# A change to a kernel

A Trainium2 kernel in raw Bass. Each change is traced through the code before it is run; then its result is given, and at the end why.

## The inputs

From the reference program:

~~~python
kernel_name = 'mk_conv_preact_d2_conv_nchw256_r2_f67811'
~~~

The reference program's inputs, by name, type and shape:

~~~text
x: float32 [2, 128, 128, 128]
L0_conv_qkv_w: float32 [384, 128]
L0_conv_qkv_b: float32 [384]
L0_conv_proj_w: float32 [128, 128]
L0_conv_proj_b: float32 [128]
L0_conv_bias_table: float32 [961, 8]
L1_conv_value_proj_w: float32 [128, 128]
L1_conv_value_proj_b: float32 [128]
L1_conv_offset_mask_w: float32 [216, 128]
L1_conv_offset_mask_b: float32 [216]
L1_conv_output_proj_w: float32 [128, 128]
L1_conv_output_proj_b: float32 [128]
~~~

## The kernel

This version passes the check below. Parts that the changes do not touch are left out, as marked.

~~~python
from contextlib import ExitStack
import concourse.bass as bass
from concourse import mybir
ALU = mybir.AluOpType
ACT = mybir.ActivationFunctionType
AX = mybir.AxisListType
F32 = mybir.dt.float32
BF16 = mybir.dt.bfloat16
I32 = mybir.dt.int32
U32 = mybir.dt.uint32
U16 = mybir.dt.uint16
B, C, H, W = 2, 128, 128, 128
PIX = H * W
P = 128
# ... lines 15 to 40 left out
G = 8
CG = C // G
OM = 3 * K2 * G
KG = K2 * G
TAPS = KS + 2
PAD = TAPS // 2
# ... lines 47 to 49 left out
YP = H + 2 * PAD
COLS = 4
GROUPS = W // COLS
LAG = 1
RES_LAG = 2
HALVES = COLS // 2
# ... lines 56 to 59 left out
INFO = 4
LEAD = 7
RING_O = 8
EPOCH = 4
EPOCHS = GROUPS // EPOCH
RING_E = 2
KI = COLS * KG
KE = EPOCH * KI
BLOCK = 16
LINES = EPOCH * COLS
HALF_UP = float(3 << 22)
PAIR = C + CG
# ... lines 72 to 77 stand in the diff
class Spot:
    def __init__(self, q, half, epoch, place):
        self.q, self.half, self.epoch, self.place = q, half, epoch, place
    def on(self, d):
        to = self.place + d
# ... lines 83 to 86 left out
    def has(self, d):
        return not isinstance(self.q, int) or 0 <= self.q + d < GROUPS
def ends_epoch(s, d):
    return (s.place + d) % EPOCH == EPOCH - 1
def first_spot(q):
    return Spot(q, q // 2, q // EPOCH, q % RING_O)
# ... lines 93 to 109 left out
def group_scales(nc, dve, moments, gst, gv, scale, shift, step, s0, part, p0, root, r0):
    nc.vector.tensor_copy(gst[:], moments).then_inc(step, 1)
    dve.wait_ge(step, count(s0 + 1))
    nc.vector.tensor_tensor(gv[:, 3:4], gst[:, 0:1], gst[:, 0:1], ALU.mult).then_inc(step, 1)
    dve.wait_ge(step, count(s0 + 2))
    nc.vector.tensor_tensor(gv[:, 2:3], gst[:, 1:2], gv[:, 3:4], ALU.subtract).then_inc(step, 1)
    dve.wait_ge(step, count(s0 + 3))
    nc.vector.tensor_scalar(gv[:, 0:1], gv[:, 2:3], GN_EPS, None, ALU.add).then_inc(part, 1)
    dve.wait_ge(root, count(r0 + 1))
    dve.wait_ge(part, count(p0 + 1))
    nc.vector.reciprocal(gv[:, 2:3], gv[:, 1:2]).then_inc(step, 1)
    dve.wait_ge(step, count(s0 + 4))
    nc.vector.tensor_tensor(gv[:, 3:4], gv[:, 2:3], gv[:, 2:3], ALU.mult).then_inc(step, 1)
    dve.wait_ge(step, count(s0 + 5))
    nc.vector.tensor_tensor(gv[:, 3:4], gv[:, 3:4], gv[:, 0:1], ALU.mult).then_inc(step, 1)
    dve.wait_ge(step, count(s0 + 6))
    nc.vector.tensor_scalar(gv[:, 3:4], gv[:, 3:4], -0.5, 1.5, ALU.mult, ALU.add).then_inc(step, 1)
    dve.wait_ge(step, count(s0 + 7))
    nc.vector.tensor_tensor(scale, gv[:, 2:3], gv[:, 3:4], ALU.mult).then_inc(step, 1)
    dve.wait_ge(step, count(s0 + 8))
    nc.vector.tensor_tensor(gv[:, 3:4], gst[:, 0:1], scale, ALU.mult).then_inc(step, 1)
    dve.wait_ge(step, count(s0 + 9))
    nc.vector.tensor_scalar(shift, gv[:, 3:4], -1.0, None, ALU.mult).then_inc(part, 1)
def sample_info(nc, pool, table, scratch, done):
    same, col = [0, KS], [1, KS]
    for i, (pattern, base, mult) in enumerate((([col, same, [0, G]], -1, 0), ([same, col, [0, G]], -1, 1),
                                               ([same, same, [1, G]], (PAD * YP + PAD) * G, 0),
                                               ([same, same, [1, G]], 0, G))):
        nc.gpsimd.iota(scratch[:, i, :], pattern=pattern, base=base, channel_multiplier=mult).then_inc(done, 1)
    pool.wait_ge(done, count(INFO))
    nc.gpsimd.tensor_copy(table.rearrange("p j i -> p i j"), scratch[:]).then_inc(done, 1)
    pool.wait_ge(done, count(INFO + 1))
    nc.gpsimd.tensor_scalar(table[:, :, 0:2], table[:, :, 0:2], -0.5, None, ALU.add).then_inc(done, 1)
class Fixed:
    def __init__(self, nc, ctx):
        def sb(name, shape, dt=F32):
            return ctx.enter_context(nc.sbuf_tensor(name, shape, dt))
# ... lines 147 to 161 left out
        self.far_at = sb("far_at", [P, RING_E, 2, 9], I32)
        self.pix_at = sb("pix_at", [P, 1])
        self.line_at = sb("line_at", [P, 1])
        self.row_at = sb("row_at", [P, 1])
        self.first_at = sb("first_at", [P, EPOCHS, 2])
        self.sum_at = sb("sum_at", [P, B * EPOCHS])
def fixed_tiles(nc, pool, fixed, scratch, consts):
# ... lines 169 to 172 left out
    nc.gpsimd.memset(fixed.far_at[:].rearrange("p e i n -> p (e i n)"), 0).then_inc(consts, 1)
# ... lines 174 to 182 left out
    pix, line, index = fixed.pix_at[:], fixed.line_at[:], fixed.row_at[:]
# ... lines 184 to 225 left out
def attention(nc, x, w_qkv, b_qkv, bv_row, rel_rev, attended, rel_rows, parts_dram, info_out, far_sums, vals, fixed, late_weights,
              b_om):
    with ExitStack() as ctx:
        def sb(name, shape, dt=F32):
            return ctx.enter_context(nc.sbuf_tensor(name, shape, dt))
        counted = []
        def sem(name):
            counted.append(ctx.enter_context(nc.semaphore(name)))
            return counted[-1]
# ... lines 235 to 263 left out
        on = sb("on", [P, 4, 2, C])
# ... lines 265 to 324 left out
        pool_passed = sem("pool_passed")
# ... lines 326 to 500 left out
        def _(pe):
# ... lines 502 to 535 left out
            def turn(p, n):
# ... lines 537 to 680 left out
        def _(dve):
# ... lines 682 to 727 left out
            def norm(win, w, par, k):
# ... lines 729 to 734 left out
                for half in range(2):
                    nc.vector.tensor_tensor(on[:, 2 * par + w, half, :].rearrange("p (h c) -> p h c", h=NH),
                                            x_view[:, half, :, 0:HD],
                                            rsum[:, half * NH:(half + 1) * NH].unsqueeze(2)
                                            .to_broadcast([P, NH, HD]), ALU.mult).then_inc(norm_done, 1)
# ... lines 740 to 777 left out
def deformable(nc, x, attended, fixed, vals, off_out, key_out, info_out, far_sums, out):
    with ExitStack() as ctx:
        def sb(name, shape, dt=F32):
            return ctx.enter_context(nc.sbuf_tensor(name, shape, dt))
        counted = []
        def sem(name):
            counted.append(ctx.enter_context(nc.semaphore(name)))
            return counted[-1]
# ... lines 786 to 788 left out
        keytab, far_at, row_at, first_at, sum_at = fixed.keytab, fixed.far_at, fixed.row_at, fixed.first_at, fixed.sum_at
# ... lines 790 to 800 left out
        off = sb("off", [P, RING_O, COLS, KG, 3])
        hat = sb("hat", [P, 3, COLS, 2 * KG])
        size = sb("size", [P, COLS, 2 * KG])
        reach = sb("reach", [P, COLS, KG])
# ... lines 805 to 808 left out
        far = sb("far", [P, RING_E, 8])
        at8 = sb("at8", [P, 8])
        least = sb("least", [P, RING_E])
# ... lines 812 to 842 stand in the diff
        key_left = sb("key_left", [1, KI], I32)
        om_ps = ctx.enter_context(nc.psum_tensor("om_ps", [P, 2, 512], F32))
        sum_ps = ctx.enter_context(nc.psum_tensor("sum_ps", [P, 2, COLS * H], F32))
        wt_ps = ctx.enter_context(nc.psum_tensor("wt_ps", [P, HALVES, 512], F32))
# ... lines 847 to 854 left out
        x1_ready = sem("x1_ready")
        g_step = sem("g_step")
        g_sum = sem("g_sum")
# ... lines 858 to 864 stand in the diff
        v_in = [sem("v_in0"), sem("v_in1")]
        xn_ready = sem("dxn_ready")
        om_done = sem("om_done")
        off_ready = sem("off_ready")
        dist_ready = sem("dist_ready")
        det_step = sem("det_step")
# ... lines 871 to 874 left out
        key_ready = sem("key_ready")
# ... lines 876 to 879 left out
        cnt_ready = sem("cnt_ready")
# ... lines 881 to 885 left out
        far_done = sem("far_done")
# ... lines 887 to 892 left out
        sp_passed = sem("d_sp_passed")
        pool_passed = sem("d_pool_passed")
        dve_passed = sem("d_dve_passed")
        act_passed = sem("d_act_passed")
        far_step = ctx.enter_context(nc.semaphore("far_step"))
        gathered = ctx.enter_context(nc.semaphore("gathered"))
# ... lines 899 to 904 stand in the diff
        X_IN = 4
        lines = x1[:].rearrange("p (y x) -> p y x", x=W)
        NA = H // COLS
        LOADS = ((W + AHEAD_V + 1) // 2, (W + AHEAD_V) // 2)
# ... lines 909 to 931 left out
        def _(sp):
            start_counts(sp, counted)
            sp.sem_inc(off_stored, 16 * RING_O)
            for b in range(B):
# ... lines 936 to 940 left out
                def load_lines(image, a):
                    n, earlier = a % X_IN, image * (NA // X_IN) + a // X_IN
                    sp.wait_ge(x_in[n], count(16 * earlier))
                    sp.dma_start(x1[:, a * (COLS * W):(a + 1) * (COLS * W)],
                                 at(x, image * (C * PIX) + a * (COLS * W), [[PIX, P], [1, COLS * W]])).then_inc(x_in[n], 16)
                def store_lines(s):
# ... lines 947 to 949 left out
                    sp.wait_ge(stored[s.place % 2], count(16 * (b * (GROUPS // 2) + s.half)))
                    if not isinstance(s.q, int):
                        sp.sem_inc(sp_passed, 1)
                    sp.dma_start(at(out, b * (C * PIX) + s.q * (COLS * W), [[PIX, P], [1, COLS * W]]),
                                 x1[:, bass.ds(s.q * (COLS * W), COLS * W)]) \
                      .then_inc(stored[s.place % 2], 16)
                def next_lines(s):
                    sp.wait_ge(stored[s.place % 2], count(16 * (b * (GROUPS // 2) + s.half + 1)))
# ... lines 958 to 983 left out
                def store_offsets(s):
# ... lines 985 to 987 left out
                    sp.wait_ge(far_done, count(b * EPOCHS + s.epoch + 1))
                    sp.sem_inc(sp_passed, 1)
                    sp.wait_ge(off_stored, count(16 * (n + RING_O)))
                    sp.dma_start(at(off_out[s.epoch_slot()], s.place % EPOCH * (COLS * W * KG * 3),
                                    [[KG * 3, P], [W * KG * 3, COLS], [1, KG * 3]]),
# ... lines 993 to 999 stand in the diff
                    if not isinstance(s.q, int):
                        sp.sem_inc(sp_passed, 1)
                    sp.dma_start(at(key_out[s.epoch_slot()], s.place % EPOCH * (COLS * W * KG), [[KG, P], [W * KG, COLS], [1, KG]]),
                                 found[:, par]).then_inc(found_out[par], 16)
                def load_keys(s):
                    n = b * EPOCHS + s.epoch
                    for par in range(2):
                        sp.wait_ge(found_out[par], count(16 * (b * (GROUPS // 2) + EPOCH // 2 * (s.epoch + 1))))
                        if not isinstance(s.q, int):
                            sp.sem_inc(sp_passed, 1)
                    sp.wait_ge(far_done, count(n + 1))
# ... lines 1011 to 1017 left out
                def load_far(s):
                    par = s.place % 2
                    sp.wait_ge(far_done, count(b * EPOCHS + s.epoch + 1 + RING_E))
# ... lines 1021 to 1026 left out
                def store_values(v, slot, turn):
                    sp.wait_ge(vrow_ready, count(b * GROUPS + v + 2))
                    sp.dma_start(at(vals, ((PAD + v * COLS) * YP + PAD) * C,
                                    [[C, P], [YP * C, COLS], [1, C]]), vrow[:, slot]).then_inc(vrow_out[slot], 16)
# ... lines 1031 to 1036 left out
                    if isinstance(v, int) and V_FIRST - ATTS <= v < V_FIRST:
                        n = v - V_FIRST + ATTS
                        if n == 0:
                            for first in range(2):
                                sp.wait_ge(vrow_out[first], count(b * (4 * GROUPS) + 16))
                        load_column(n, n, b * LOADS[n % 2] + n // 2)
                each_step(sp, store_values)
                for slot in range(VROWS):
                    sp.wait_ge(vrow_out[slot], count((b + 1) * (4 * GROUPS)))
# ... lines 1046 to 1048 left out
                def columns(s):
                    for r in range(COLS):
                        n = COLS * s.q + r
                        sp.wait_ge(prod_ready, count(2 * (b * W + n)))
# ... lines 1053 to 1068 left out
                if b + 1 < B:
                    sp.wait_ge(prod_ready, count(2 * (b + 1) * W))
                    for a in range(ATTS):
                        sp.dma_start(att[:, a], at(attended, ((b + 1) * NA + a) * (COLS * W * C),
                                                   [[C, P], [W * C, COLS], [1, C]])).then_inc(att_in[a], 16)
                for q in range(GROUPS - RES_LAG - 1, GROUPS):
                    store_lines(first_spot(q))
                if b + 1 < B:
                    for q in range(GROUPS - RES_LAG - 2, GROUPS):
                        next_lines(first_spot(q))
            for par in range(2):
                sp.wait_ge(stored[par], count(16 * B * (GROUPS // 2)))
# ... lines 1081 to 1086 stand in the diff
                        pool.wait_ge(x_in[n], count(16 * (b * (NA // X_IN) + i + 1)))
                        pool.sem_inc(pool_passed, 1)
                        rows = lines[:, bass.ds((X_IN * i + n) * COLS, COLS), :]
                        nc.gpsimd.tensor_tensor(rows, rows, bproj_sb[:].unsqueeze(1).to_broadcast([P, COLS, W]),
                                                ALU.add).then_inc(b_added, 1)
                pool.wait_ge(g_sq, count(2 * b + 2))
                pool.sem_inc(pool_passed, 1)
                def normalise(v):
# ... lines 1095 to 1110 stand in the diff
                    ins.then_inc(far_step, 1)
                def settle():
                    pool.wait_ge(far_step, steps[0])
                def then(ins):
                    step(ins)
                    settle()
                def restart():
                    steps[0] = 0
                    pool.sem_clear(far_step)
                def gather(dst, src, index, signal, offset=0):
                    pool.indirect_dma_start(out=dst, out_offset=None, in_=src,
                                            in_offset=bass.IndirectOffsetOnAxis(ap=index.bitcast(U32), axis=0),
                                            element_offset=offset).then_inc(signal, 16)
                table = vals.rearrange("x y (g c) -> (x y g) c", c=CG)
# ... lines 1125 to 1167 stand in the diff
                        restart()
                        then(nc.gpsimd.tensor_copy(some_keys[:], keys[:, slot, bass.ds(u * KI, KI)]))
                        then(nc.gpsimd.tensor_scalar(rest[:], some_keys[:], least[:, slot:slot + 1], None, ALU.is_lt))
                        then(nc.gpsimd.tensor_tensor(some_keys[:], some_keys[:], rest[:], ALU.mult))
                        then(nc.gpsimd.tensor_reduce(key_sum[:], some_keys[:], AX.C, ALU.add))
                        then(nc.gpsimd.tensor_copy(key_left[:], key_sum[:]))
                        with pool.Fori(0, KI) as j:
                            left = pool.value_load(key_left[0:1, bass.ds(j, 1)], min_val=0, max_val=P * KE)
# ... lines 1176 to 1215 stand in the diff
            pe.sem_inc(v_done, 1)
            pe.sem_inc(sum_done, 2 * 2)
            pe.sem_inc(t_done, RING_F)
            with pe.Fori(0, B) as b:
                with pe.Fori(0, NA // ATTS) as i:
                    for place in range(ATTS):
                        a = b * NA + ATTS * i + place
                        pe.wait_ge(att_in[place], count(16 * (b * (NA // ATTS) + i + 1)))
# ... lines 1224 to 1230 left out
                def offsets(q, src):
                    n = b * GROUPS + q
                    if not isinstance(q, int) or q >= AHEAD_OFF:
                        pe.wait_ge(xn_ready, count(b * (GROUPS - AHEAD_OFF) + q - AHEAD_OFF + 1))
# ... lines 1235 to 1241 left out
                    mm.then_inc(om_done, 1)
                def weights(q, half):
                    n = b * GROUPS + q
                    pe.wait_ge(tt_ready, count(n + 1))
                    if not isinstance(q, int) or q > 0:
                        pe.wait_ge(prod_ready, count(2 * (b * W + COLS * q + 2 * half + 2 - COLS)))
                    nc.tensor.matmul(wt_ps[:, half, 0:2 * TAP_W], bom_ones[:], no_col[:].to_broadcast([P, 2 * TAP_W]),
                                     start=True, stop=False)
                    acc = wt_ps[:, half, 0:2 * TAP_W].rearrange("p (r a k) -> p r a k", r=2, a=TAPS)
                    for jx in range(3):
                        for jy in range(3):
                            mm = nc.tensor.matmul(acc[:, :, jx:jx + KS, jy * G:(jy + KS) * G], ident[:],
                                                  tt[:, jx, jy, 2 * half:2 * half + 2].rearrange(
                                                      "p r (a k) -> p r a k", a=KS),
                                                  start=False, stop=(jx + jy == 4))
                    mm.then_inc(wt_ready, 1)
# ... lines 1258 to 1275 left out
                def turn(s):
# ... lines 1277 to 1282 left out
                def project(s):
                    n = b * GROUPS + s.q
                    pe.wait_ge(ssum_ready, count(n + 2))
                    pe.wait_ge(res_ready, count(n))
                    nc.tensor.matmul(out_ps[:], wout_sb[:], ssum[:, s.place % RING_S], start=True, stop=True) \
# ... lines 1288 to 1294 stand in the diff
                    taps(s.q, par, 1)
                    if s.has(LEAD - 1) and ends_epoch(s, LEAD - 1):
                        count_far(s.on(LEAD - 1).epoch)
                    if s.has(1):
                        weights(s.on(1).q, 0)
                    taps(s.q, par, 2)
                    if s.has(-LAG):
                        turn(s.on(-LAG))
                    if s.has(LEAD + 1):
                        offsets(s.on(LEAD + 1).q, xn[:, (s.place + LEAD + 1) % 2])
# ... lines 1305 to 1314 stand in the diff
                                              start=True, stop=True)
                    mm.then_inc(v_done, 1)
                    if isinstance(v, int):
                        if v < AHEAD_OFF:
                            offsets(v, xv[:, slot])
# ... lines 1320 to 1326 stand in the diff
                for q in range(GROUPS - 2 * LAG, GROUPS):
                    project(first_spot(q))
        @block.scalar
        def _(act):
            act.sem_inc(ssum_ready, 1)
            with act.Fori(0, B) as b:
# ... lines 1333 to 1335 left out
                def normalise(q, par, older):
                    act.wait_ge(om_done, count(older))
# ... lines 1338 to 1345 left out
                def read_offsets(s):
                    n = b * GROUPS + s.q
                    act.wait_ge(om_done, count(n + 1))
                    act.wait_ge(off_stored, count(16 * (n + 1)))
                    act.sem_inc(act_passed, 1)
# ... lines 1351 to 1357 stand in the diff
                    if 0 in steps:
                        act.wait_ge(tt_ready, count(n))
                    for j in [j for j in steps if j < 3]:
                        nc.scalar.activation(xy(hat[:, j]), xy_off(s), ACT.Abs,
# ... lines 1362 to 1366 left out
                def read_sums(q, place):
# ... lines 1368 to 1371 left out
                    nc.scalar.copy(ssum[:, place], sum_ps[:, place % 2]).then_inc(ssum_ready, 1)
                def group(s):
                    if s.has(LEAD):
                        read_offsets(s.on(LEAD))
                    if s.has(LEAD + 1):
                        normalise(s.on(LEAD + 1).q, (s.place + LEAD + 1) % 2, b * GROUPS + s.q + LEAD)
                    if s.has(2):
                        hats(s.on(2))
# ... lines 1380 to 1386 stand in the diff
                                act.wait_ge(om_done, count(b * GROUPS + AHEAD_OFF))
                            elif v - XVS < AHEAD_OFF:
                                act.wait_ge(om_done, count(b * GROUPS + v - XVS + 1))
                        src = lines[:, v * COLS:(v + 1) * COLS, :] if isinstance(v, int) else \
                            lines[:, bass.ds(v * COLS, COLS), :]
                        nc.scalar.activation(xv[:, slot], src, ACT.Identity, bias=gn[:, 1:2],
                                             scale=gn[:, 0:1]).then_inc(vn_ready[0], 1)
# ... lines 1394 to 1405 left out
        def _(dve):
# ... lines 1407 to 1409 left out
            with dve.Fori(0, B) as b:
                with dve.Fori(0, NA // 2) as i:
                    for par in range(2):
# ... lines 1413 to 1417 left out
                        nc.vector.tensor_tensor(rows, sum_ps[:, par], rows, ALU.add).then_inc(a_read, 1)
# ... lines 1419 to 1426 left out
                nc.vector.scalar_tensor_tensor(out=ex[:, 1:2], in0=mv[:, 0:1], scalar=mv[:, 0:1], in1=mv[:, 1:2],
                                               op0=ALU.mult, op1=ALU.add).then_inc(g_step, 1)
# ... lines 1429 to 1431 left out
                def find_far(s):
                    n = b * GROUPS + s.q
                    u, par = s.place % EPOCH, s.place % 2
# ... lines 1435 to 1444 stand in the diff
                        op0=ALU.is_gt, op1=ALU.mult).then_inc(det_step, 1)
                def flags(s):
                    n, slot = b * EPOCHS + s.epoch, s.epoch_slot()
# ... lines 1448 to 1453 left out
                    nc.vector.tensor_scalar(far[:, slot], top[:], 0.5, None, ALU.is_gt).then_inc(key_ready, 1)
                    nc.vector.tensor_copy(least[:, slot:slot + 1], top[:, 7:8]).then_inc(key_ready, 1)
                    nc.vector.tensor_scalar(at8[:], top[:], 1.0, 1.0, ALU.max, ALU.subtract).then_inc(key_ready, 1)
                    dve.wait_ge(key_ready, count(5 * n + 3))
                    nc.vector.tensor_copy(far_at[:, slot, 0, 0:8], at8[:]).then_inc(key_ready, 1)
                    nc.vector.tensor_scalar(far_at[:, slot, 1, 0:8], at8[:], row_at[:, 0:1], None, ALU.add) \
                      .then_inc(key_ready, 1)
                def read_counts(s):
# ... lines 1462 to 1465 left out
                    nc.vector.tensor_reduce(total[:], some[:], AX.X, ALU.add).then_inc(cnt_step, 1)
                    dve.wait_ge(cnt_step, count(2 * n + 2))
                    dve.wait_ge(key_ready, count(5 * n + 5))
                    nc.vector.tensor_copy(rounds[:, slot:slot + 1], total[:]).then_inc(cnt_ready, 1)
                def tap_terms(s):
# ... lines 1471 to 1478 stand in the diff
                    for jx in range(3):
                        ins = nc.vector.tensor_tensor(tt[:, jx], hat[:, jx, :, 0:KG].unsqueeze(1)
                                                      .to_broadcast([P, 3, COLS, KG]), my[:], ALU.mult)
                    ins.then_inc(tt_ready, 1)
                def products(q, par, r):
# ... lines 1484 to 1488 left out
                    held = tap_pieces(par if r >= 2 else 1 - par, (r + 2) % COLS)[0][1]
                    for piece, (first, last) in enumerate(tap_pieces(par, r)):
                        dve.wait_ge(sum_done, count(2 * n + (1 if last <= held else 2)))
                        at, wide = (slot + first) % RING, last - first
                        nc.vector.tensor_tensor(
# ... lines 1494 to 1496 left out
                            .unsqueeze(2).to_broadcast([P, wide * TAPS * G, CG]), ALU.mult).then_inc(prod_ready, 1)
                def result(q):
# ... lines 1499 to 1502 left out
                    nc.vector.scalar_tensor_tensor(out=dst, in0=out_ps[:].rearrange("p (r y) -> p r y", y=H),
                                                   scalar=bout_sb[:, 0:1], in1=dst, op0=ALU.add,
                                                   op1=ALU.add).then_inc(res_ready, 1)
                def group(s):
                    par = s.place % 2
                    ended = s.has(LEAD - 1) and ends_epoch(s, LEAD - 1)
                    products(s.q, par, 0)
                    if ended:
                        flags(s.on(LEAD - 1))
# ... lines 1512 to 1518 stand in the diff
                        read_counts(s.on(LEAD - 1))
                    if s.has(-RES_LAG):
                        result(s.on(-RES_LAG).q)
                    products(s.q, par, 3)
                def value(v, slot, turn):
                    if isinstance(v, int) and 0 <= v - 2 < LEAD:
                        find_far(first_spot(v - 2))
                    dve.wait_ge(v_done, count(b * GROUPS + v + 2))
                    dve.wait_ge(vrow_out[slot], count(b * (4 * GROUPS) + 16 * turn))
                    nc.vector.tensor_tensor(vrow[:, slot], sum_ps[:, slot % 2].rearrange("p (r c) -> p r c", c=C),
# ... lines 1529 to 1541 stand in the diff
def program(nc, x, w_qkv, b_qkv, bv, rel, w_proj, b_proj, w_value, b_value, w_om, b_om, w_out, b_out, out):
    attended = nc.dram_tensor("attended", (B, H, W, C), F32, kind="Internal").ap()
    rel_rows = nc.dram_tensor("rel_rows", (WS, NH * REL * WS), F32, kind="Internal").ap()
    parts_dram = nc.dram_tensor("parts_dram", (2, P, 3 * 2 * 2 * NT), BF16, kind="Internal").ap()
    vals = nc.dram_tensor("vals", (XP, YP, C), F32, kind="Internal").ap()
    off_out = [nc.dram_tensor(f"off_out{n}", (P * KE, 3), F32, kind="Internal").ap() for n in range(RING_E)]
    key_out = [nc.dram_tensor(f"key_out{n}", (P * KE,), F32, kind="Internal").ap() for n in range(RING_E)]
    info_out = nc.dram_tensor("info_out", (KE, INFO), F32, kind="Internal").ap()
# ... lines 1550 to 1559 left out
def kernel(x, L0_conv_qkv_w, L0_conv_qkv_b, L0_conv_proj_w, L0_conv_proj_b, L0_conv_bias_table,
# ... lines 1561 to 1587 left out
    ins = {n: nc.dram_tensor(n, a.shape, F32, kind="ExternalInput").ap() for n, a in arrays.items()}
# ... lines 1589 to 1592 left out
~~~

## The check

Each version is built for the chip and then run in the instruction-level simulator with its race detector on. The run must end, and the outputs must be finite and agree with the reference within bounds. A version can fail by a data race, a semaphore race, a deadlock, NaN or inf, wrong values, a read of memory that it has not written, or a refusal by the build. The simulator fills memory that was never written with NaN and refuses most reads of bytes that still belong to an earlier tile. The race detector takes semaphore waits and drains, with what follows from them, as order. Queue order serves between TensorE's matmuls and transposes, except in the row-tile case below; on another engine it does not order a compute instruction's write after an earlier compute instruction's read, whatever the distance. It also counts as data races, when nothing orders them, two engines on one PSUM bank and 32-partition quadrant, reads included; two matmuls from different row tiles of one tiling mode into one bank and quadrant; and two Pool instructions in which different Q7 cores both read or both write the same 16 partitions, the cores being counted from each operand's start partition. A wait on an engine's compute instruction covers its earlier compute instructions. Most reads of SBUF or PSUM bytes last written under another tensor's name are refused, padding included.

## Change 1, to the kernel above

~~~diff
--- before.py
+++ after.py
@@ -72,6 +72,8 @@
 VROWS = 4
 XVS = 4
 V_FIRST, V_LAST = 12, 24
+V_ACT = V_FIRST // 2 + GROUPS - V_FIRST
+ROUNDS = 8
 AHEAD_OFF = LEAD + 1
 def count(n):
     return max(n, 0) + 1 if isinstance(n, int) else n + 1
@@ -812,31 +814,36 @@
         some = sb("some", [1, 8])
         total = sb("total", [1, 1])
         rounds = sb("rounds", [1, RING_E], I32)
-        mf = sb("mf", [P, RING_O, COLS, KG])
         my = sb("my", [P, 3, COLS, KG])
         tt = sb("tt", [P, 3, 3, COLS, KG])
         prod = sb("prod", [P, 2, TAPS, TAPS * C])
         ssum = sb("ssum", [P, RING_S, COLS * H])
         fsum = sb("fsum", [P, RING_F, COLS, C])
         xv = prod[:, 0].rearrange("p t c -> p (t c)")[:, 0:XVS * COLS * H].rearrange("p (s r y) -> p s r y", s=XVS, r=COLS)
-        pos = sb("pos", [P, 2], I32)
         is_far = sb("is_far", [P, 1])
-        o_sel = sb("o_sel", [P, 3])
-        i_sel = sb("i_sel", [P, INFO])
-        loc = sb("loc", [P, 2])
-        low = sb("low", [P, 2])
-        side = sb("side", [P, 3, 2])
+        rest_at = sb("rest_at", [P, 2], I32)
+        rest_atf = sb("rest_atf", [P, 1])
+        o_sel = sb("o_sel", [P, ROUNDS, 3])
+        i_sel = sb("i_sel", [P, ROUNDS, INFO])
+        loc = sb("loc", [P, ROUNDS, 2])
+        low = sb("low", [P, ROUNDS, 2])
+        centre = sb("centre", [P, ROUNDS, 2])
+        side = sb("side", [P, 3, ROUNDS, 2])
+        edge = sb("edge", [P, 2, ROUNDS, 2])
         first_e = sb("first_e", [P, 2])
         sum_e = sb("sum_e", [P, 1])
-        wm = sb("wm", [P, 1])
-        wy = sb("wy", [P, 2])
-        w4 = sb("w4", [P, 2, 2])
-        idxf = sb("idxf", [P, 1])
-        idx = sb("idx", [P, 1], I32)
+        wm = sb("wm", [P, ROUNDS])
+        wy = sb("wy", [P, ROUNDS, 2])
+        w4 = sb("w4", [P, ROUNDS, 2, 2])
+        held = sb("held", [P, ROUNDS, 2, 2])
+        idxf = sb("idxf", [P, 2, ROUNDS])
+        idx = sb("idx", [P, ROUNDS + 1], I32)
+        sidx = sb("sidx", [P, ROUNDS], I32)
+        idx1 = sb("idx1", [P, 1], I32)
+        sidx1 = sb("sidx1", [P, 1], I32)
         gath = sb("gath", [P, 2, PAIR])
         gsum = sb("gsum", [P, 2, 2, CG])
         gval = sb("gval", [P, CG])
-        sidx = sb("sidx", [P, 1], I32)
         some_keys = sb("some_keys", [P, KI])
         rest = sb("d_rest", [P, KI])
         key_sum = sb("key_sum", [1, KI])
@@ -858,7 +865,6 @@
         g_root = sem("g_root")
         g_sq = sem("g_sq")
         vn_ready = [sem("vn_ready0"), sem("vn_ready1")]
-        vn_late = sem("vn_late")
         v_done = sem("dv_done")
         vrow_ready = sem("vrow_ready")
         vrow_out = [sem(f"vrow_out{n}") for n in range(VROWS)]
@@ -899,6 +905,7 @@
         fetched = ctx.enter_context(nc.semaphore("fetched"))
         scattered = ctx.enter_context(nc.semaphore("scattered"))
         off_stored = sem("off_stored")
+        no_index = sem("no_index")
         block = ctx.enter_context(nc.Block())
         x_chan = x.rearrange("b c h w -> b c (h w)")
         out_chan = out.rearrange("b c h w -> b c (h w)")
@@ -993,7 +1000,7 @@
                                  off[:, s.place].rearrange("p r k t -> p r (k t)")).then_inc(off_stored, 16)
                 def store_found(s):
                     n, par = b * GROUPS + s.q, s.place % 2
-                    sp.wait_ge(det_step, count(3 * n + 3))
+                    sp.wait_ge(det_step, count(2 * n + 2))
                     if not isinstance(s.q, int):
                         sp.sem_inc(sp_passed, 1)
                     sp.wait_ge(found_out[par], count(16 * (b * (GROUPS // 2) + s.half)))
@@ -1081,6 +1088,8 @@
         @block.gpsimd
         def _(pool):
             pool.sem_inc(far_done, RING_E)
+            nc.gpsimd.memset(idx[:], 0).then_inc(no_index, 1)
+            pool.wait_ge(no_index, count(1))
             with pool.Fori(0, B) as b:
                 with pool.Fori(0, NA // X_IN) as i:
                     for n in range(X_IN):
@@ -1095,16 +1104,12 @@
                     if v >= XVS:
                         pool.wait_ge(v_done, count(b * GROUPS + v - XVS + 2))
                         pool.sem_inc(pool_passed, 1)
-                        if v - XVS < AHEAD_OFF:
-                            pool.wait_ge(om_done, count(b * GROUPS + v - XVS + 1))
-                            pool.sem_inc(pool_passed, 1)
+                        pool.wait_ge(om_done, count(b * GROUPS + v - XVS + 1))
+                        pool.sem_inc(pool_passed, 1)
                     nc.gpsimd.tensor_scalar(xv[:, v % XVS], lines[:, v * COLS:(v + 1) * COLS, :], gn[:, 0:1], gn[:, 1:2],
-                                            ALU.mult, ALU.add).then_inc(vn_ready[1] if v < V_LAST else vn_late, 1)
-                for v in (*range(1, V_LAST, 2), *range(V_LAST, GROUPS)):
+                                            ALU.mult, ALU.add).then_inc(vn_ready[1], 1)
+                for v in range(1, V_FIRST, 2):
                     normalise(v)
-                for slot in range(VROWS):
-                    pool.wait_ge(vrow_out[slot], count((b + 1) * (4 * GROUPS)))
-                    pool.sem_inc(pool_passed, 1)
                 steps, off_now = [0], [None]
                 def step(ins):
                     steps[0] += 1
@@ -1125,43 +1130,62 @@
                 def clear(s):
                     pool.dma_reset(range(s.num, s.num + 1))
                     pool.sem_clear(s)
-                def look_up():
-                    gather(i_sel[:], info_out, pos[:, 0:1], fetched)
-                    gather(o_sel[:], off_now[0], pos[:, 1:2], fetched)
+                def look_up(t, info_at, off_at):
+                    gather(i_sel[:, t, :], info_out, info_at, fetched)
+                    gather(o_sel[:, t, :], off_now[0], off_at, fetched)
                 def epoch_base(e):
                     step(nc.gpsimd.tensor_copy(first_e[:].unsqueeze(1), first_at[:, bass.ds(e, 1), :]))
                     then(nc.gpsimd.tensor_copy(sum_e[:], sum_at[:, bass.ds(b * EPOCHS + e, 1)]))
-                def far_round(flagged, look_ahead):
-                    pool.wait_ge(fetched, 32)
-                    clear(fetched)
-                    step(nc.gpsimd.tensor_tensor(wm[:], o_sel[:, 2:3], flagged, ALU.mult))
-                    then(nc.gpsimd.tensor_tensor(loc[:], o_sel[:, 0:2], i_sel[:, 0:2], ALU.add))
-                    then(nc.gpsimd.tensor_tensor(loc[:], loc[:], first_e[:], ALU.add))
-                    then(nc.gpsimd.tensor_scalar(loc[:], loc[:], -1.5, W - 0.5, ALU.max, ALU.min))
-                    then(nc.gpsimd.tensor_scalar(low[:], loc[:], HALF_UP, HALF_UP, ALU.add, ALU.subtract))
-                    then(nc.gpsimd.tensor_scalar(idxf[:], low[:, 0:1], float(YP * G), i_sel[:, 2:3], ALU.mult, ALU.add))
-                    then(nc.gpsimd.tensor_scalar(idx[:], low[:, 1:2], float(G), idxf[:, 0:1], ALU.mult, ALU.add))
+                def corner_weights(n, flagged):
+                    step(nc.gpsimd.tensor_tensor(wm[:, 0:n], o_sel[:, 0:n, 2], flagged, ALU.mult))
+                    step(nc.gpsimd.tensor_scalar(sidx[:, 0:n], i_sel[:, 0:n, 3], sum_e[:, 0:1], None, ALU.add))
+                    then(nc.gpsimd.tensor_tensor(centre[:, 0:n], i_sel[:, 0:n, 0:2],
+                                                 first_e[:].unsqueeze(1).to_broadcast([P, n, 2]), ALU.add))
+                    then(nc.gpsimd.tensor_tensor(loc[:, 0:n], o_sel[:, 0:n, 0:2], centre[:, 0:n], ALU.add))
+                    then(nc.gpsimd.tensor_scalar(loc[:, 0:n], loc[:, 0:n], -1.5, W - 0.5, ALU.max, ALU.min))
+                    then(nc.gpsimd.tensor_scalar(low[:, 0:n], loc[:, 0:n], HALF_UP, HALF_UP, ALU.add, ALU.subtract))
+                    step(nc.gpsimd.tensor_scalar(idxf[:, 0, 0:n], low[:, 0:n, 0], float(YP * G), None, ALU.mult))
+                    step(nc.gpsimd.tensor_scalar(idxf[:, 1, 0:n], low[:, 0:n, 1], float(G), None, ALU.mult))
+                    step(nc.gpsimd.tensor_tensor(side[:, 2, 0:n], loc[:, 0:n], low[:, 0:n], ALU.subtract))
+                    then(nc.gpsimd.tensor_tensor(centre[:, 0:n], low[:, 0:n], centre[:, 0:n], ALU.subtract))
+                    step(nc.gpsimd.tensor_tensor(idxf[:, 0, 0:n], idxf[:, 0, 0:n], idxf[:, 1, 0:n], ALU.add))
+                    step(nc.gpsimd.tensor_scalar(side[:, 1, 0:n], side[:, 2, 0:n], 0.5, None, ALU.add))
+                    step(nc.gpsimd.tensor_scalar(side[:, 0, 0:n], side[:, 2, 0:n], -1.0, 0.5, ALU.mult, ALU.add))
+                    step(nc.gpsimd.tensor_scalar(edge[:, 0, 0:n], centre[:, 0:n], -0.5, None, ALU.add))
+                    then(nc.gpsimd.tensor_scalar(edge[:, 1, 0:n], centre[:, 0:n], 0.5, None, ALU.add))
+                    step(nc.gpsimd.tensor_tensor(idxf[:, 1, 0:n], idxf[:, 0, 0:n], i_sel[:, 0:n, 2], ALU.add))
+                    step(nc.gpsimd.tensor_tensor(wy[:, 0:n].rearrange("p n d -> p d n"),
+                                                 side[:, 0:2, 0:n, 1],
+                                                 wm[:, 0:n].unsqueeze(1).to_broadcast([P, 2, n]), ALU.mult))
+                    then(nc.gpsimd.tensor_tensor(edge[:, :, 0:n], edge[:, :, 0:n], edge[:, :, 0:n], ALU.mult))
+                    step(nc.gpsimd.tensor_copy(idx[:, 0:n], idxf[:, 1, 0:n]))
+                    then(nc.gpsimd.tensor_scalar(edge[:, :, 0:n], edge[:, :, 0:n], 1.5625, None, ALU.is_lt))
+                    for c in range(2):
+                        step(nc.gpsimd.tensor_tensor(w4[:, 0:n, c], side[:, c, 0:n, 0].unsqueeze(2).to_broadcast([P, n, 2]),
+                                                     wy[:, 0:n], ALU.mult))
+                        step(nc.gpsimd.tensor_tensor(held[:, 0:n, c].rearrange("p n d -> p d n"), edge[:, :, 0:n, 1],
+                                                     edge[:, c, 0:n, 0].unsqueeze(1).to_broadcast([P, 2, n]), ALU.mult))
+                    settle()
+                    then(nc.gpsimd.tensor_scalar(held[:, 0:n], held[:, 0:n], -1.0, 1.0, ALU.mult, ALU.add))
+                    then(nc.gpsimd.tensor_tensor(w4[:, 0:n], w4[:, 0:n], held[:, 0:n], ALU.mult))
+                def gather_corners(index):
+                    then(nc.gpsimd.tensor_copy(idx1[:], index))
                     for dx in range(2):
-                        gather(gath[:, dx, :], table, idx[:], gathered, dx * YP * C)
-                    then(nc.gpsimd.tensor_tensor(side[:, 2], loc[:], low[:], ALU.subtract))
-                    step(nc.gpsimd.tensor_scalar(side[:, 1], side[:, 2], 0.5, None, ALU.add))
-                    then(nc.gpsimd.tensor_scalar(side[:, 0], side[:, 2], -1.0, 0.5, ALU.mult, ALU.add))
-                    then(nc.gpsimd.tensor_scalar(wy[:], side[:, 0:2, 1], wm[:, 0:1], None, ALU.mult))
-                    then(nc.gpsimd.tensor_tensor(w4[:], side[:, 0:2, 0].unsqueeze(2).to_broadcast([P, 2, 2]),
-                                                 wy[:].unsqueeze(1).to_broadcast([P, 2, 2]), ALU.mult))
-                    pool.wait_ge(scattered, 16)
-                    clear(scattered)
-                    then(nc.gpsimd.tensor_scalar(sidx[:], i_sel[:, 3:4], sum_e[:, 0:1], None, ALU.add))
-                    look_ahead()
+                        gather(gath[:, dx, :], table, idx1[:], gathered, dx * YP * C)
+                def far_round(weights, place, look_ahead):
                     pool.wait_ge(gathered, 32)
                     clear(gathered)
                     corners = bass.AP(gath[:].tensor, gath[:].offset, [gath[:].ap[0], [PAIR, 2], [C, 2], [1, CG]])
-                    then(nc.gpsimd.tensor_tensor(gsum[:], corners, w4[:].unsqueeze(3).to_broadcast([P, 2, 2, CG]),
+                    then(nc.gpsimd.tensor_tensor(gsum[:], corners, weights.unsqueeze(3).to_broadcast([P, 2, 2, CG]),
                                                  ALU.mult))
+                    look_ahead()
                     then(nc.gpsimd.tensor_tensor(gsum[:, 0], gsum[:, 0], gsum[:, 1], ALU.add))
+                    pool.wait_ge(scattered, 16)
+                    clear(scattered)
+                    step(nc.gpsimd.tensor_copy(sidx1[:], place))
                     then(nc.gpsimd.tensor_tensor(gval[:], gsum[:, 0, 0], gsum[:, 0, 1], ALU.add))
                     pool.indirect_dma_start(out=far_sums,
-                                            out_offset=bass.IndirectOffsetOnAxis(ap=sidx[:].bitcast(U32), axis=0),
+                                            out_offset=bass.IndirectOffsetOnAxis(ap=sidx1[:].bitcast(U32), axis=0),
                                             in_=gval[:], in_offset=None, compute_op=ALU.add).then_inc(scattered, 16)
                 def far_rest(e, slot):
                     with pool.Fori(0, EPOCH) as u:
@@ -1176,40 +1200,63 @@
                             with pool.If(left > 0):
                                 restart()
                                 then(nc.gpsimd.tensor_copy(is_far[:], some_keys[:, bass.ds(j, 1)]))
-                                then(nc.gpsimd.tensor_scalar(idxf[:], is_far[:], 1.0, 1.0, ALU.max, ALU.subtract))
+                                then(nc.gpsimd.tensor_scalar(rest_atf[:], is_far[:], 1.0, 1.0, ALU.max, ALU.subtract))
                                 step(nc.gpsimd.tensor_scalar(is_far[:], is_far[:], 0.5, None, ALU.is_gt))
-                                step(nc.gpsimd.tensor_copy(pos[:, 0:1], idxf[:]))
-                                then(nc.gpsimd.tensor_scalar(pos[:, 1:2], idxf[:], row_at[:, 0:1], None, ALU.add))
-                                look_up()
-                                far_round(is_far[:], lambda: None)
-                with pool.Fori(0, EPOCHS // RING_E) as i:
+                                step(nc.gpsimd.tensor_copy(rest_at[:, 0:1], rest_atf[:]))
+                                then(nc.gpsimd.tensor_scalar(rest_at[:, 1:2], rest_atf[:], row_at[:, 0:1], None, ALU.add))
+                                look_up(0, rest_at[:, 0:1], rest_at[:, 1:2])
+                                pool.wait_ge(fetched, 32)
+                                clear(fetched)
+                                corner_weights(1, is_far[:])
+                                gather_corners(idx[:, 0:1])
+                                far_round(w4[:, 0], sidx[:, 0:1], lambda: None)
+                def prepare(e, slot):
+                    n = b * EPOCHS + e
+                    pool.wait_ge(key_ready, count(5 * n + 5))
+                    pool.sem_inc(pool_passed, 1)
+                    pool.wait_ge(off_stored, count(16 * (b * GROUPS + EPOCH * (e + 1) + RING_O)))
+                    pool.sem_inc(pool_passed, 1)
+                    off_now[0] = off_out[slot]
+                    restart()
+                    epoch_base(e)
+                    for t in range(ROUNDS):
+                        if t >= 2:
+                            pool.wait_ge(fetched, 32 * (t - 1))
+                        look_up(t, far_at[:, slot, 0, t:t + 1], far_at[:, slot, 1, t:t + 1])
+                    pool.wait_ge(fetched, 32 * ROUNDS)
+                    clear(fetched)
+                    corner_weights(ROUNDS, far[:, slot, 0:ROUNDS])
+                def far_list(e, slot):
+                    pool.wait_ge(cnt_ready, count(b * EPOCHS + e + 1))
+                    pool.sem_inc(pool_passed, 1)
+                    n_rounds = pool.value_load(rounds[0:1, slot:slot + 1], min_val=0, max_val=8)
+                    with pool.If(n_rounds > 0):
+                        off_now[0] = off_out[slot]
+                        restart()
+                        gather_corners(idx[:, 0:1])
+                        pool.sem_inc(scattered, 16)
+                        with pool.Fori(0, n_rounds) as t:
+                            restart()
+                            far_round(w4[:, bass.ds(t, 1)].rearrange("p n c d -> p (n c) d"), sidx[:, bass.ds(t, 1)],
+                                      lambda: gather_corners(idx[:, bass.ds(t + 1, 1)]))
+                        pool.wait_ge(gathered, 32)
+                        clear(gathered)
+                        with pool.If(n_rounds > 7):
+                            far_rest(e, slot)
+                        pool.wait_ge(scattered, 16)
+                        clear(scattered)
+                    pool.sem_inc(far_done, 1)
+                prepare(0, 0)
+                for slot in range(VROWS):
+                    pool.wait_ge(vrow_out[slot], count((b + 1) * (4 * GROUPS)))
+                    pool.sem_inc(pool_passed, 1)
+                with pool.Fori(0, EPOCHS // RING_E - 1) as i:
                     for slot in range(RING_E):
-                        e = RING_E * i + slot
-                        pool.wait_ge(cnt_ready, count(b * EPOCHS + e + 1))
-                        pool.sem_inc(pool_passed, 1)
-                        n_rounds = pool.value_load(rounds[0:1, slot:slot + 1], min_val=0, max_val=8)
-                        with pool.If(n_rounds > 0):
-                            pool.wait_ge(off_stored, count(16 * (b * GROUPS + EPOCH * (e + 1) + RING_O)))
-                            pool.sem_inc(pool_passed, 1)
-                            off_now[0] = off_out[slot]
-                            restart()
-                            epoch_base(e)
-                            then(nc.gpsimd.tensor_copy(pos[:], far_at[:, slot, :, 0]))
-                            look_up()
-                            pool.sem_inc(scattered, 16)
-                            with pool.Fori(0, n_rounds) as t:
-                                restart()
-                                def look_ahead():
-                                    then(nc.gpsimd.tensor_copy(pos[:].unsqueeze(2), far_at[:, slot, :, bass.ds(t + 1, 1)]))
-                                    look_up()
-                                far_round(far[:, slot, bass.ds(t, 1)], look_ahead)
-                            pool.wait_ge(fetched, 32)
-                            clear(fetched)
-                            with pool.If(n_rounds > 7):
-                                far_rest(e, slot)
-                            pool.wait_ge(scattered, 16)
-                            clear(scattered)
-                        pool.sem_inc(far_done, 1)
+                        far_list(RING_E * i + slot, slot)
+                        prepare(RING_E * i + slot + 1, (slot + 1) % RING_E)
+                far_list(EPOCHS - RING_E, 0)
+                prepare(EPOCHS - 1, 1)
+                far_list(EPOCHS - 1, 1)
         @block.tensor
         def _(pe):
             pe.sem_inc(a_done, ATTS - 1)
@@ -1288,7 +1335,8 @@
                       .then_inc(out_done, 1)
                 def group(s):
                     par = s.place % 2
-                    weights(s.q, 1)
+                    if not isinstance(s.q, int) or s.q > 0:
+                        weights(s.q, 1)
                     taps(s.q, par, 0)
                     if s.has(-2 * LAG):
                         project(s.on(-2 * LAG))
@@ -1305,10 +1353,10 @@
                     taps(s.q, par, 3)
                 def value(v, slot, turn):
                     par = slot % 2
-                    if isinstance(v, int) and v >= V_LAST:
-                        pe.wait_ge(vn_late, count(b * (GROUPS - V_LAST) + v - V_LAST + 1))
+                    if isinstance(v, int) and v < V_FIRST:
+                        pe.wait_ge(vn_ready[par], count(b * (V_FIRST // 2 if par else V_ACT) + v // 2 + 1))
                     else:
-                        pe.wait_ge(vn_ready[par], count(b * (V_LAST // 2) + turn * (VROWS // 2) + slot // 2 + 1))
+                        pe.wait_ge(vn_ready[0], count(b * V_ACT + V_FIRST // 2 + v - V_FIRST + 1))
                     pe.wait_ge(vrow_ready, count(b * GROUPS + v))
                     for r in range(COLS):
                         mm = nc.tensor.matmul(sum_ps[:, par, r * C:(r + 1) * C], xv[:, slot, r, :], wvalue_sb[:],
@@ -1320,7 +1368,8 @@
                         if v == V_LAST:
                             count_far(0)
                         if v == V_LAST:
-                            weights(0, 0)
+                            for half in range(HALVES):
+                                weights(0, half)
                 each_step(pe, value)
                 each_group(pe, group)
                 turn(first_spot(GROUPS - 1))
@@ -1351,7 +1400,7 @@
                     nc.scalar.copy(off[:, s.place].rearrange("p (h r) k t -> p h (r k t)", h=HALVES),
                                    om_ps[:, :, 0:2 * OM]).then_inc(off_ready, 1)
                     act.wait_ge(off_ready, count(n + 1))
-                    act.wait_ge(det_step, count(3 * n))
+                    act.wait_ge(det_step, count(2 * n))
                     nc.scalar.activation(xy(size[:]), xy_off(s), ACT.Abs).then_inc(size_ready, 1)
                 def hats(s, steps=range(6)):
                     n = b * GROUPS + s.q
@@ -1380,7 +1429,7 @@
                     if s.has(-LAG):
                         read_sums(s.on(-LAG).q, (s.place - LAG) % RING_S)
                 def value(v, slot, turn):
-                    if slot % 2 == 0 and (not isinstance(v, int) or v < V_LAST):
+                    if slot % 2 == 0 or not isinstance(v, int) or v >= V_FIRST:
                         if not isinstance(v, int) or v >= XVS:
                             act.wait_ge(v_done, count(b * GROUPS + v - XVS + 2))
                             if not isinstance(v, int):
@@ -1435,10 +1484,7 @@
                     dve.wait_ge(size_ready, count(n + 1))
                     dve.wait_ge(found_out[par], count(16 * (b * (GROUPS // 2) + s.half)))
                     nc.vector.tensor_tensor(reach[:], size[:, :, 0:KG], size[:, :, KG:], ALU.max).then_inc(det_step, 1)
-                    dve.wait_ge(det_step, count(3 * n + 1))
-                    nc.vector.scalar_tensor_tensor(out=mf[:, s.place], in0=reach[:], scalar=1.0,
-                                                   in1=off[:, s.place, :, :, 2],
-                                                   op0=ALU.is_le, op1=ALU.mult).then_inc(det_step, 1)
+                    dve.wait_ge(det_step, count(2 * n + 1))
                     nc.vector.scalar_tensor_tensor(
                         out=found[:, par], in0=reach[:], scalar=1.0,
                         in1=keytab[:, u * KI:(u + 1) * KI].rearrange("p (r k) -> p r k", k=KG),
@@ -1471,8 +1517,7 @@
                     n = b * GROUPS + s.q
                     c = b * (NORM + STEPS * GROUPS) + NORM + STEPS * s.q
                     dve.wait_ge(hat_ready, count(3 * n + 3))
-                    dve.wait_ge(det_step, count(3 * n + 2))
-                    nc.vector.tensor_tensor(my[:], hat[:, :, :, KG:], mf[:, s.place].unsqueeze(1)
+                    nc.vector.tensor_tensor(my[:], hat[:, :, :, KG:], off[:, s.place, :, :, 2].unsqueeze(1)
                                             .to_broadcast([P, 3, COLS, KG]), ALU.mult).then_inc(coef_step, 1)
                     dve.wait_ge(coef_step, count(c + 1))
                     dve.wait_ge(wt_ready, count(2 * n))
@@ -1512,7 +1557,7 @@
                     if s.has(LEAD):
                         find_far(s.on(LEAD))
                     products(s.q, par, 1)
-                    if s.has(1):
+                    if s.has(1) and (not isinstance(s.q, int) or s.q > 0):
                         tap_terms(s.on(1))
                     products(s.q, par, 2)
                     if ended:
@@ -1529,13 +1574,14 @@
                                             bvalue_sb[:].unsqueeze(1).to_broadcast([P, COLS, C]),
                                             ALU.add).then_inc(vrow_ready, 1)
                     if isinstance(v, int):
-                        if v == 2 * EPOCH - 1:
+                        if v == V_FIRST - 2:
                             flags(first_spot(EPOCH - 1))
                         if v == V_LAST + 1:
                             read_counts(first_spot(0))
                         if v == V_FIRST - 1:
                             tap_terms(first_spot(0))
                 each_step(dve, value)
+                tap_terms(first_spot(1))
                 each_group(dve, group)
                 for q in range(GROUPS - RES_LAG, GROUPS):
                     result(q)
~~~

### Trace

1. The diff, in order.
   - Constants: `V_ACT` = 12//2 + 32 - 12 = 26, and `ROUNDS` = 8.
   - Buffers: `mf` and `pos` go; Pool tiles gain a `ROUNDS` axis; `edge`, `held`, `centre`, `idx1`, `sidx1`, `rest_at`, `rest_atf` are new.
   - Semaphores: `vn_late` goes, `no_index` comes.
   - `det_step` drops from 3 to 2 per group in `store_found`, `read_offsets` and `find_far`.
   - Pool normalises only odd v below 12.
   - `prepare` fetches eight rounds ahead; `corner_weights` is batched; `far_list` and `far_round` are reworked.
   - PE: both halves of `weights(0, half)` run at v = 24, and `weights(0,1)` leaves group 0.
   - ACT normalises every v from 12 on.
   - DVE: `flags` for epoch 0 moves to v = 10, `tap_terms(1)` moves before the groups, and `my` reads `off` directly.

2. `vn_ready`. Does each PE wait match its producer? Pool makes v = 1, 3, ..., 11, six per sample; v = 11 needs `b*6 + 11//2 + 1` = 6. ACT makes v = 0, 2, ..., 10 (six), then 12..31 (twenty), 26 in all. v = 12 needs 6 + 0 + 1 = 7 and v = 31 needs 26. The slot reuse has `v_done, count(b * GROUPS + v - XVS + 2)`, and `v_done` starts one up, so it means value v-4 is done. Pool's v stays at or below 11, so its `om_done` wait at v-4 ≤ 7 names an existing early offset. The counts close.

3. `det_step` and `off`. `find_far` now increments twice: `reach`, then `found`. Its wait is 2n+1 and `store_found` waits 2n+2. Without `mf`, `tap_terms` reads `off[:, s.place]` later than before. Can ACT overwrite it? In group q, `read_offsets(q+7)` writes slot (q-1)%8 after `act.wait_ge(det_step, count(2 * n))`, hence after `find_far(q+6)`, which DVE runs in group q-1. `tap_terms(q-1)` ran in group q-2, earlier on DVE, and a wait covers an engine's earlier instructions. For q = 2, slot 1 was read before the groups began. Closed. Lines 1448-1453 of `flags` are left out.

4. First groups. `weights(0,0)` and `weights(0,1)` at v = 24 need `tt_ready` 1, given by `tap_terms(0)` at v = 11. `tap_terms(1)` waits `wt_ready` 2, which both halves now supply before the groups. Group 0 on PE runs `weights(1,0)`, needing `tt_ready` 2, given after DVE's `each_step`. Group 0 on DVE skips `tap_terms(1)`, and group 1 runs `tap_terms(2)`. The count stays one per group. The place of `hats(1)` is in left-out ACT lines, but `group` begins at `hats(s.on(2))`, so it belongs before the groups. No cycle shows.

5. Arithmetic without the mask. A hat covers corners at -1, 0, 1 of the centre. `loc` and `centre` both carry the -0.5 of `sample_info`, so `low - centre ∓ 0.5` gives the true corner distance. Its square is below 1.5625 exactly for -1, 0 and 1. `held` is the product over both axes, and `1 - held` removes from the far sum just the corners the hats keep. With offset 1.5 in x, hat(1) = 0.5 remains near and corner 2 goes to the far list. The batched shapes agree: `held[:, 0:n, c]` as d, n takes `edge[:, :, 0:n, 1]` times the broadcast x edge. Values close.

6. Indices. Round t = 7 looks ahead to `idx[:, 8]`; `idx` has nine columns and column 8 keeps the memset 0, ordered by `no_index`. Unflagged entries yield `max(top,1)-1` = 0, a valid row. `corner_weights` fills `sidx`, `w4` and `idx[0:8]` before `far_list`. Closed.

7. Rounds. `far_round` waits `gathered` 32, clears, multiplies `gath` and settles, and only then `look_ahead` rewrites `idx1` and `gath`. `sidx1` and `gval` are rewritten after `scattered` reaches 16. Exactly two gathers or one scatter are outstanding at each of these waits. `far_step` is settled before every `restart`. Closed.

8. Epoch order. The loop runs e = 0..5 with `prepare(1..6)`, then 6, `prepare(7)`, 7. `prepare(e+1)` needs `off_stored` of epoch e+1; its store waits `far_done` for epoch e+1, that is, with the starting 2, e lists finished, and `far_list(e)` has already finished. `far_at[slot]` is written under `key_ready` 5n+5. No deadlock here.

9. `fetched` in `prepare`. The lines are
   `if t >= 2: pool.wait_ge(fetched, 32 * (t - 1))` and `look_up(t, ...)`, where one `look_up` issues two gathers of 16 each on `fetched`. By hand: t = 0 and t = 1 issue four gathers, 64 increments in flight, with no wait. At t = 2 the wait asks for 32. Which gathers supply it? Intended are the two of t = 0. But the gathers of t = 1 are already in flight on the same semaphore, and nothing orders their increments behind the first pair's. The Trainium skill's DMA page states that two DMAs in flight on one semaphore can satisfy such a threshold with the later one's early engine completions, and that one queue does not order completion. At t = 3 the wait is 64 with up to 96 issued; at t = 7 it is 192 with 224 issued. Each of the six waits has a set of increments larger than its threshold.

10. Does the laxity harm data? The rounds write separate `i_sel[:, t]` and `o_sel[:, t]`, and the final `pool.wait_ge(fetched, 32 * ROUNDS)` asks 256 with exactly 256 issued, so no Pool read is early. The intermediate waits look like a throttle on the queue. The check nevertheless counts a wait that different increments can meet as a failure in itself. In the old code `fetched` was waited at 32 with only two gathers issued and then cleared. Most other printed DMA streams use per-slot semaphores (`vrow_out[slot]`, `stored[s.place % 2]`, `x_in[n]`) or, as `off_stored`, wait for the preceding transfer first.

11. Weighing. Value counts, ring reuse, corner arithmetic and round order all close. The remaining fault is the partial `fetched` wait. It stands on every run, in the first `prepare(0, 0)` at t = 2, whether or not any point is far. The forecast is a semaphore race there. The reservation is that a detector treating one Pool queue's DMA completions as ordered would let it through.

Verdict before the run: it fails with a semaphore race (chance of passing: 36 in 100).

### Result

The version failed with a semaphore race.

~~~text
SemaphoreRace: Pool (I-10257) waits for semaphore $216 fetched >= 32, which can be met by Pool (I-10245) (incremented it to 16), Pool (I-10248) (incremented it to 32) and also by Pool (I-10251) (incremented it to 48), Pool (I-10254) (incremented it to 64): on hardware the wait may pass after either.
~~~

## Trying a fix

Step 9 found it: I-10257 is the t = 2 wait on fetched for 32, counted from I-10245 and I-10248 of round 0, while I-10251 and I-10254 of round 1 can supply it too. The waits at t = 3 to 7 have the same slip.

~~~diff
--- before.py
+++ after.py
@@ -1221,6 +1221,6 @@
                     epoch_base(e)
                     for t in range(ROUNDS):
-                        if t >= 2:
-                            pool.wait_ge(fetched, 32 * (t - 1))
+                        if t >= 2 and t % 2 == 0:
+                            pool.wait_ge(fetched, 32 * t)
                         look_up(t, far_at[:, slot, 0, t:t + 1], far_at[:, slot, 1, t:t + 1])
                     pool.wait_ge(fetched, 32 * ROUNDS)
~~~

At t = 2, 4 and 6 the waits ask for 64, 128 and 192, exactly what has been issued, so each needs every increment in flight, and later gathers come after the wait. At most two rounds stay in flight, as was intended; the last wait remains 256. No semaphore or byte of space is added. The remaining risk is a second fault behind this one, in the batched weights or in left-out lines around the moved `flags` and `tap_terms`. Chance of passing: 77 in 100.

The patched version passed the check.

The run confirms that the exact counts clear the report; the patched version was not run on a chip. The patch cures the race but adds more order than needed: round 2 now waits for round 1, round 4 for round 3 and round 6 for round 5, so those overlaps of the change are given up. The odd rounds need no wait, because at most the round before is still in flight. The printed lines show no other place to mend.

## Why change 1 failed

The check's rule decides: an uncounted increment that could help meet the wait in place of a counted one is safe only when ordered after the wait or after the increments counted. Nothing ordered the later gathers so. Before the change, only one round was outstanding at each wait on `fetched`, and it was then cleared.

By the code, a chip's data would not suffer: no result is read before the wait for all 256, and the early waits still cap the outstanding increments. Not run on a chip.

The trace in hindsight. The forecast was right, and steps 9 and 10 decided it.

Step 7 is false in "Exactly two gathers or one scatter are outstanding at each of these waits": in the first `far_round` of a list no scatter is outstanding, and `pool.sem_inc(scattered, 16)` supplies the 16. Its conclusion stands.

Step 3 is false where it has `read_offsets(q+7)` write its slot of `off` after `act.wait_ge(det_step, count(2 * n))`: the `nc.scalar.copy(off[:, s.place]...)` stands before that wait, which precedes only the write of `size`. Its conclusion holds by another route: the copy follows `act.wait_ge(om_done, count(n + 1))`, and on PE `offsets(q+7)` comes after `weights(q, 0)`, which waits for the `tt_ready` of `tap_terms(q)`, later on DVE than `tap_terms(q-1)`.

The result settles the reservation of step 11: Pool-queue completions are not taken as ordered. Step 4 rested on left-out ACT lines for `hats(1)`, and step 3 left lines of `flags` unread; the patched version keeps those changes and passed.

To carry over. When a change issues further DMAs ahead on a semaphore that was waited and cleared per round, add up what is issued on it at each wait: a threshold below that total can be met by the later DMAs, unless their increments are ordered after those that the wait counts.
